# A change to a kernel

A Trainium2 kernel in Tile. Each change is traced through the code before it is run; then its result is given, and at the end why.

## The inputs

The reference program's inputs, by name, type and shape:

~~~text
x: float32 [4, 64, 64, 256]
L0_conv_in_w: float32 [256, 256]
L0_conv_in_b: float32 [256]
L0_conv_out_w: float32 [256, 256]
L0_conv_out_b: float32 [256]
L0_conv_off_w: float32 [256, 144]
L0_conv_off_b: float32 [144]
L0_conv_mask_w: float32 [256, 72]
L0_conv_mask_b: float32 [72]
L0_conv_dw_k: float32 [256, 1, 3, 3]
L0_conv_bn_g: float32 [256]
L0_conv_bn_b: float32 [256]
L0_conv_bn_m: float32 [256]
L0_conv_bn_v: float32 [256]
L1_attn_Wt: float32 [256, 32]
L1_attn_Wx: float32 [32, 256]
L1_attn_bh: float32 [32]
L1_attn_Wa: float32 [32, 1]
L1_attn_ba: float32 [1]
L1_ffn_attention_mask: float32 [8, 1, 1, 4096]
L1_ffn_wr: float32 [256, 1]
L1_ffn_br: float32 [1]
L1_ffn_w1: float32 [256, 1024]
L1_ffn_b1: float32 [1024]
L1_ffn_w2: float32 [1024, 256]
L1_ffn_b2: float32 [256]
~~~

## The kernel

This version passes the check below. Parts that the changes do not touch are left out, as marked.

~~~python
import functools
from contextlib import ExitStack, contextmanager
from types import SimpleNamespace
import concourse.bass as bass
import concourse.tile as tile
from concourse import mybir
from concourse._compat import with_exitstack
from concourse.masks import make_identity
F32 = mybir.dt.float32
R32 = mybir.dt.float32r
I32 = mybir.dt.int32
AF = mybir.ActivationFunctionType
ALU = mybir.AluOpType
AX = mybir.AxisListType
PSUM = bass.MemoryType.PSUM
P = 128
NB, H, W, C = 4, 64, 64, 256
L = H * W
NT = L // P
CC = C // P
G, K2 = 8, 9
GP = G * K2
CG = C // G
GH = G // CC
PITCH = 66
NPOS = (H + 4) * PITCH + 4
SLAB = 8
WIN = 5
QX, QY = 16, 8
WX, WY = QX + WIN - 1, QY + WIN - 1
HALF = WX // 2 * WY
RUN = ((WIN - 1) * WY + WIN) * G
SLOTS = 4
STEPS = 7 * (H // QY) * (W // QX) + 12
LEAD = 2
U = 32
QB = 512
NQ = L // QB
PVB = 8
KC = 128
REACH = 40.0
KH = 2048
FF = 1024
NSEL = L // 2 - 1
NSORT = L // 2
@with_exitstack
def layers_kernel(ctx: ExitStack, tc: tile.TileContext, a, out: bass.AP):
# ... lines 48 to 52 left out
    def scratch(name, shape, dtype=F32):
        return [nc.dram_tensor(f"{name}{n}", shape, dtype, kind="Internal").ap() for n in range(NB)]
# ... lines 55 to 58 left out
    band_d = [nc.dram_tensor(f"band{i}", [P, 2 * HALF * G], F32, kind="Internal").ap() for i in range(SLOTS)]
# ... lines 60 to 66 left out
    const = ctx.enter_context(tc.tile_pool(name="const", bufs=1))
    def load_const(pool, name, shape, src):
        t = pool.tile(shape, F32, name=name)
        nc.sync.dma_start(out=t, in_=src)
        return t
    def load_columns(pool, name, src):
        n = src.shape[0] // P
        return load_const(pool, name, [P, n, 1], src.rearrange("(k p o) -> p k o", p=P, o=1))
    def load_rows(pool, name, src):
        return load_const(pool, name, [P, src.shape[0]], src.partition_broadcast(P))
    ident = const.tile([P, P], F32, name="ident")
    make_identity(nc, ident)
    eps5 = const.tile([P, 1], F32, name="eps5")
    nc.vector.memset(eps5, 1e-5)
    one_c = const.tile([P, 1], F32, name="one_c")
    nc.vector.memset(one_c, 1.0)
    large = const.tile([P, NB], I32, name="large")
    wide = const.tile([1, NB], I32, name="wide")
    omax = const.tile([P, NB, NT], F32, name="omax")
    tmv = const.tile([P, NT, 2], F32, name="tmv")
    wr = load_rows(const, "wr", a["L1_ffn_wr"].rearrange("d o -> (d o)"))
    br = load_rows(const, "br", a["L1_ffn_br"])
    txy = const.tile([P, 2, GP], F32, name="txy")
    gi = const.tile([P, GP], F32, name="gi")
    with tc.tile_pool(name="iot", bufs=1) as iot:
        it = iot.tile([P, 3, GP], I32, name="it")
# ... lines 93 to 97 left out
    def inv_std(pool, var, n, tag):
        r = pool.tile([P, n], F32, tag=tag, name=tag)
        nc.scalar.activation(r, var, AF.Sqrt, bias=eps5)
        nc.vector.reciprocal(r, r)
        return r
    cb = ctx.enter_context(tc.tile_pool(name="cb", bufs=1))
# ... lines 104 to 106 left out
    wqk = cb.tile([P, CC, 4, U], F32, name="wqk")
    bqk = cb.tile([P, 1], F32, name="bqk")
    wa2 = cb.tile([P, 1], F32, name="wa2")
# ... lines 110 to 118 left out
    top = cb.tile([P, 1], F32, name="top")
    nshift = cb.tile([P, 1], F32, name="nshift")
# ... lines 121 to 124 left out
    sel = cb.tile([P, 2, P], F32, name="sel")
    csel = cb.tile([P, 2], F32, name="csel")
    with tc.tile_pool(name="selp", bufs=1) as sp, tc.tile_pool(name="ps_c", bufs=2, space=PSUM) as ps_c:
        wxr = load_const(sp, "wxr", [U, C], a["L1_attn_Wx"])
        for k in range(CC):
            px = ps_c.tile([P, U], F32, tag="pw", name="px")
# ... lines 131 to 134 left out
        ip = sp.tile([P, 2], I32, name="ip")
        fp = sp.tile([P, 2], F32, name="fp")
# ... lines 137 to 140 left out
        grp = sp.tile([P, 4], F32, name="grp")
        bit = sp.tile([P, P], I32, name="bit")
        bitf = sp.tile([P, P], F32, name="bitf")
        acc = sp.tile([P, P], F32, name="acc")
        for blk, (size, first, count) in enumerate(((5, 0, 4), (6, 20, 2))):
# ... lines 146 to 166 left out
            pc = ps_c.tile([P, 1], F32, tag="pw", name="pc")
# ... lines 168 to 174 left out
    below = cb.tile([P, P], F32, name="below")
# ... lines 176 to 179 left out
    ones = cb.tile([P, P], F32, name="ones")
    nc.vector.memset(ones, 1.0)
    tok = cb.tile([P, NT, 2], F32, name="tok")
    slotr = cb.tile([P, P], F32, name="slotr")
    spare = cb.tile([P, 1], F32, name="spare")
    part = cb.tile([P, 1], I32, name="part")
    nibble = cb.tile([P, 15], I32, name="nibble")
    nc.gpsimd.iota(nibble, pattern=[[1, 15]], base=1, channel_multiplier=0)
    with tc.tile_pool(name="iot2", bufs=1) as iot:
        it = iot.tile([P, NT], I32, name="it2")
# ... lines 190 to 192 left out
        it3 = iot.tile([P, P], I32, name="it3")
# ... lines 194 to 198 left out
    def rows(i):
        return slice(i * P, (i + 1) * P)
    S = SimpleNamespace(gather=True, hold=False, fills=None, left=0, tables=[], listing=True)
    @contextmanager
    def scope(*pools):
        with ExitStack() as st:
            for name, bufs, psum in pools:
                kw = {"space": PSUM} if psum else {}
                setattr(S, name, st.enter_context(tc.tile_pool(name=name, bufs=bufs, **kw)))
            yield
            for name, _, _ in pools:
                delattr(S, name)
    keep = tc.keep_in_program_order
    in_order = mybir.DependencyInfo(mybir.DependencyClass.Sync, mybir.DependencyReason.DATA)
    class Pinned:
        def __init__(self, engine):
            self.engine = engine
        def __getattr__(self, name):
            op = getattr(self.engine, name)
            return lambda *args, **kw: keep(op(*args, **kw))
    pinned = Pinned(nc.vector)
    def offsets_and_weights(images, slab):
# ... lines 221 to 223 left out
        inb2 = ca.tile([P, C], F32, name="inb2")
        inbl = ca.tile([P, C], F32, name="inbl")
        inside = ca.tile([P, PITCH + P + 1], F32, name="inside")
# ... lines 227 to 235 left out
        def by_offset(dst, both, masks):
            for o in range(2):
                nc.vector.tensor_copy(
                    dst[:, o * GP : (o + 1) * GP].rearrange("p (s g) -> p s g", g=G),
                    both.rearrange("p (g s o) -> p o s g", s=K2, o=2)[:, o],
                )
            nc.vector.tensor_copy(
                dst[:, 2 * GP :].rearrange("p (s g) -> p s g", g=G), masks.rearrange("p (g s) -> p s g", s=K2)
            )
        womr = S.a_ld.tile([P, CC, 3 * GP], F32, tag="xt", name="womr")
        nc.sync.dma_start(out=womr[:, :, : 2 * GP], in_=a["L0_conv_off_w"].rearrange("(k p) f -> p k f", p=P))
        nc.sync.dma_start(out=womr[:, :, 2 * GP :], in_=a["L0_conv_mask_w"].rearrange("(k p) f -> p k f", p=P))
        wom = ca.tile([P, CC, 3 * GP], F32, name="wom")
        for k in range(CC):
            by_offset(wom[:, k], womr[:, k, : 2 * GP], womr[:, k, 2 * GP :])
        ombr = S.a_ld.tile([P, 3 * GP], F32, tag="xt", name="ombr")
        nc.sync.dma_start(out=ombr[:, : 2 * GP], in_=a["L0_conv_off_b"].partition_broadcast(P))
        nc.sync.dma_start(out=ombr[:, 2 * GP :], in_=a["L0_conv_mask_b"].partition_broadcast(P))
        omb = ca.tile([P, 1, 3 * GP], F32, name="omb")
# ... lines 255 to 262 left out
        bnsh = ca.tile([P, CC], F32, name="bnsh")
        nc.vector.tensor_mul(bnsh, bns, bnm.rearrange("p k o -> p (k o)"))
        nc.vector.tensor_sub(bnsh, bnb.rearrange("p k o -> p (k o)"), bnsh)
        gavg = ca.tile([P, P // 8, 8], F32, name="gavg")
# ... lines 267 to 272 left out
        w5b = [ca.tile([P, slab, WIN, WY * G], F32, name=f"w5{i}") for i in range(2)]
        for w5 in w5b:
            nc.gpsimd.memset(w5, 0.0)
        diag = ca.tile([P, CC, K2, P], F32, name="diag")
# ... lines 277 to 279 left out
        def front(n):
            xn = S.a_xn.tile([P, CC, PITCH, PITCH], F32, tag="xn", name="xn")
# ... lines 282 to 286 left out
            st = S.a_sm.tile([P, CC, 8, 6], F32, tag="st", name="st")
            mv = S.a_sm.tile([P, CC, 2], F32, tag="mv", name="mv")
            gm = S.a_sm.tile([P, CC], F32, tag="gm", name="gm")
            gv = S.a_sm.tile([P, CC], F32, tag="gv", name="gv")
            gavgf = gavg.rearrange("p a b -> p (a b)")
            xts, ptfs, pgs = {}, {}, []
            def load(s):
                xts[s] = S.a_ld.tile([P, 4, C], F32, tag="xt", name="xt")
                nc.sync.dma_start(
                    out=xts[s], in_=x_d[n, s * 512 : (s + 1) * 512].rearrange("(t p) c -> p t c", p=P)
                )
            def turned(s):
# ... lines 299 to 303 left out
                for k in range(CC):
                    pt = S.a_t.tile([P, 4, P], F32, tag="pt", name="pt")
# ... lines 306 to 315 left out
            def counted(s):
                for k, ptf in enumerate(ptfs.pop(s)):
                    vec.bn_stats(st[:, k, s, :], ptf)
            def of_group(src):
                pgs.append(S.a_t.tile([P, CC], F32, tag="pt", name="pg"))
                pe.matmul(pgs[-1], gavgf, src, start=True, stop=True)
            def means():
                for k in range(CC):
                    vec.bn_aggr(mv[:, k, :], st[:, k].rearrange("p s f -> p (s f)"))
            def variances():
                vec.tensor_copy(gm, pgs[0])
                vec.tensor_sub(gv, mv[:, :, 0], gm)
                vec.tensor_mul(gv, gv, gv)
                vec.tensor_add(gv, gv, mv[:, :, 1])
            def normalised():
                gr = inv_std(S.a_sm, pgs[1], CC, "gr")
                vec.scalar_tensor_tensor(gm, gm, -1.0, gr, ALU.mult, ALU.mult)
                for k in range(CC):
                    inner = xn[:, k, 1 : 1 + H, 1 : 1 + W]
                    nc.scalar.activation(
                        inner, inner, AF.Identity, bias=gm[:, k : k + 1], scale=gr[:, k : k + 1]
                    )
# ... lines 338 to 349 left out
        for s, (one, two, three, four) in front(images[0]).items():
            for step in (one, three, two, four):
                step()
        def image(at):
# ... lines 354 to 356 left out
            def projection(s):
                for i in range(8 * s, 8 * s + 8 + s // 3):
# ... lines 359 to 361 left out
                    pm = S.a_m.tile([P, C], F32, tag="pm", name="pm")
# ... lines 363 to 369 left out
                    xt = S.a_ld.tile([P, C], F32, tag="xt1", name="xt1", bufs=3)
# ... lines 371 to 378 left out
            def pairs(i):
                q0 = LEAD + 2 * PITCH + i * P
                x2 = S.a_ld.tile([P, 2, C], F32, tag="x2", name="x2", bufs=3)
                nc.sync.dma_start(
                    out=x2.rearrange("p c e -> p (c e)"),
                    in_=bass.AP(xt_d[n].tensor, xt_d[n].offset + q0 * C, [[C, P], [1, 2 * C]]),
                )
                tb = S.a_ld.tile([P, G, 2, CG], F32, tag="tb", name="tb", bufs=2)
                nc.scalar.copy(tb.rearrange("p g c e -> p c g e"), x2.rearrange("p c (g e) -> p c g e", g=G))
                nc.scalar.dma_start(out=tabw[q0 : q0 + P], in_=tb.rearrange("p g c e -> p (g c e)"))
            x1s, raws = {}, {}
            def convolution(s):
                x1 = S.a_wk.tile([P, CC, slab * P], F32, tag="x1", name="x1")
                x1s[s] = x1
                r0 = 2 * slab * s
                for k in range(CC):
# ... lines 395 to 406 left out
                    for o in range(0, slab * P, 512):
                        pc = S.a_m.tile([P, 8, W], F32, tag="pm", name="pc")
# ... lines 409 to 418 left out
            def taps(s):
                x1 = x1s.pop(s)
                raw = S.a_wk.tile([P, slab, 3 * GP], F32, tag="raw", name="raw")
                for t in range(0, slab, 2):
                    po = S.a_m.tile([P, 2, 3 * GP], F32, tag="pm", name="po")
# ... lines 424 to 433 left out
                red = S.a_sm.tile([P, slab, G, 1], F32, tag="red", name="red")
# ... lines 435 to 439 left out
            def window(s):
# ... lines 441 to 448 left out
                hat = S.a_w1p.tile([P, 3, slab, 2 * GP], F32, tag="hat", name="hat")
# ... lines 450 to 460 left out
                for ey in range(3):
                    mxy = S.a_w1p.tile([P, 3, slab, GP], F32, tag="mxy", name="mxy")
# ... lines 463 to 481 left out
        after = {}
# ... lines 483 to 515 left out
    def positions(fl, vec):
        pp = S.ps_m.tile([P, 2, NT], F32, tag="pm", name="pp")
        nc.tensor.matmul(pp[:, 0, :], below, fl, start=True, stop=True)
        nc.tensor.matmul(pp[:, 1, :], ones, fl, start=True, stop=True)
        before = [S.two.tile([P, NT], F32, tag=f"bf{i}", name=f"bf{i}") for i in range(2)]
# ... lines 521 to 530 left out
    def list_tokens(n):
        fl = S.two.tile([P, NT], F32, tag="fl", name="fl")
# ... lines 533 to 538 left out
        pl = S.ps_m.tile([P, 2], F32, tag="pm", name="pl")
        for i in range(NT):
            if i % 2 == 0:
                oh = S.sb.tile([P, 2, P], F32, tag="oh", name="oh")
# ... lines 543 to 547 left out
        ls = S.two.tile([P, 2], F32, tag="ls", name="ls")
        nc.vector.tensor_copy(ls, pl)
        uf = S.smp.tile([P, 1], F32, tag="uf", name="uf")
# ... lines 551 to 554 left out
    def exact_rows(n, uf, out_rows):
        ui = S.smp.tile([P, 1], I32, tag="ui", name="ui")
        nc.vector.tensor_copy(ui, uf)
        rf = S.smp.tile([P, 1], F32, tag="rf", name="rf")
        nc.vector.tensor_scalar(rf, uf, float(L - 1), None, ALU.min)
        ri = S.smp.tile([P, 4], I32, tag="rii", name="rii")
# ... lines 561 to 565 left out
        hw = S.smp.tile([P, 2], F32, tag="hw", name="hw")
        nc.vector.tensor_copy(hw, ri[:, 2:4])
        rw = S.dn.tile([P, 3 * GP], F32, tag="rw", name="rw")
# ... lines 569 to 572 left out
        xr = S.sb.tile([P, C], F32, tag="xre", name="xre", bufs=1)
# ... lines 574 to 578 left out
        pos = S.dn.tile([P, 2, GP], F32, tag="pos", name="pos")
# ... lines 580 to 585 left out
        ti = S.dn.tile([P, 2, GP], I32, tag="tii", name="tii")
        fl = S.dn.tile([P, 2, GP], F32, tag="flo", name="flo")
        gt = S.dn.tile([P, 2, GP], F32, tag="gtt", name="gtt")
# ... lines 589 to 598 left out
        wg = S.dn.tile([P, GP, 2, 2], F32, tag="wg", name="wg")
# ... lines 600 to 604 left out
        so = S.dn.tile([P, G, CG], F32, tag="so", name="so")
        for g in range(G):
            ga = S.dn.tile([P, K2, 2, 2, CG], F32, tag="ga", name="ga")
# ... lines 608 to 627 left out
        pt = S.ps_m.tile([P, CC, P], F32, tag="pm", name="pso")
# ... lines 629 to 631 left out
        sT = S.dn.tile([P, CC, P], F32, tag="sT", name="sT")
        nc.vector.tensor_copy(sT, pt)
        yield True
        pm = S.ps_m.tile([P, C], F32, tag="pm", name="pme")
        for k in range(CC):
            nc.tensor.matmul(pm, sT[:, k, :], outw[:, k, :], start=(k == 0), stop=(k == CC - 1))
        tt = S.dn.tile([P, C], F32, tag="tte", name="tte")
# ... lines 639 to 641 left out
    def put_rows(n, ui, tt):
        nc.gpsimd.indirect_dma_start(
            out=t_d[n], out_offset=bass.IndirectOffsetOnAxis(ap=ui, axis=0), in_=tt, in_offset=None
        )
    def sample_image(n, deep=1):
        S.left = STEPS
        exact, single, held = [], None, {}
# ... lines 649 to 652 left out
        def at(i):
            ty, tx = divmod(i, W // QX)
            return slice(QY * ty, QY * (ty + 1)), slice(QX * tx, QX * (tx + 1)), QY * ty, QX * tx
        def weights(i):
            ys, xs, _, _ = at(i)
            slot = band_d[i % SLOTS]
            pitch = 2 * HALF * G
            nc.sync.dma_start(
                out=bass.AP(slot.tensor, slot.offset, [[QX * pitch + G, QY], [pitch + WY * G, QX], [1, RUN]]),
                in_=wc_d[n].rearrange("(y x) c -> y x c", x=W)[ys, xs],
            )
            for b in range(2):
                wq = held[i, "w", b] = S.dn.tile([P, HALF * G], F32, tag="wq", name="wq", bufs=3)
                nc.sync.dma_start(out=wq, in_=slot[:, b * HALF * G : (b + 1) * HALF * G])
        def places(i):
            ys, xs, y0, x0 = at(i)
            for b in range(2):
                xw = held[i, "x", b] = S.dn.tile([P, C], F32, tag="xw", name="xw", bufs=4)
                q0 = LEAD + y0 * PITCH + x0 - 1 + b * WX // 2
                nc.sync.dma_start(
                    out=xw[:HALF],
                    in_=bass.AP(xt_d[n].tensor, xt_d[n].offset + q0 * C, [[C, WX // 2], [PITCH * C, WY], [1, C]]),
                )
            xr = held[i, "r"] = S.dn.tile([P, C], F32, tag="xr", name="xr", bufs=2)
            nc.sync.dma_start(out=xr, in_=x_d[n].rearrange("(y x) c -> y x c", x=W)[ys, xs])
            keep(nc.gpsimd.tensor_add(xr, xr, outb))
        def turned(i, f, b):
            pt = S.ps_m.tile([P, 4, P], F32, tag="pm", name="ptq")
            wq = held[i, "w", b].rearrange("p (q g) -> p g q", g=G)
            for g in range(4):
                keep(nc.tensor.transpose(pt[:HALF, g, :], wq[:, 4 * f + g, :], ident))
            def drain():
                wt = held[i, "t", f, b] = S.dn.tile([P, 4 * P], F32, tag="wt", name="wt", bufs=4)
                keep(nc.vector.tensor_copy(wt[:HALF], pt[:HALF].rearrange("p g q -> p (g q)")))
            return drain
        def summed(i, f):
            pm = S.ps_m.tile([P, P], F32, tag="pm", name="pmq")
# ... lines 690 to 697 left out
            def drain():
                if f == 0:
                    held[i, "a"] = S.dn.tile([P, CC, P], F32, tag="ac", name="ac", bufs=2)
                keep(nc.vector.tensor_copy(held[i, "a"][:, f, :], pm))
            return drain
        def sent(i):
            po = S.ps_m.tile([P, C], F32, tag="pm", name="poq")
            ac = held.pop((i, "a"))
            for f in range(CC):
                keep(nc.tensor.matmul(po, ac[:, f, :], outw[:, f, :], start=(f == 0), stop=(f == CC - 1)))
            def drain():
                ys, xs, _, _ = at(i)
                xr = held.pop((i, "r"))
                keep(nc.vector.tensor_add(xr, po, xr))
                nc.sync.dma_start(out=t_d[n][:L].rearrange("(y x) c -> y x c", x=W)[ys, xs], in_=xr)
            return drain
# ... lines 714 to 722 left out
        drains = []
        def fill(op):
            drains.append(op[0](*op[1:]) if op else lambda: None)
        for k, op in enumerate(order):
# ... lines 727 to 750 left out
        S.left = 0
    def sample_any(n):
# ... lines 753 to 755 left out
        ):
            cur = S.two.tile([P, 1], F32, tag="cur", name="cur")
# ... lines 758 to 764 left out
    def normalise(v, mv):
        r = inv_std(S.two, mv[:, :, 1], NT, "lnr")
        for i in range(NT):
            nc.vector.tensor_scalar(
                v[:, i, :C], v[:, i, :C], mv[:, i, 0:1], r[:, i : i + 1], ALU.subtract, ALU.mult
            )
    def row_stats(mv, row, vec=nc.vector):
        st = S.sb.tile([P, 6], F32, tag="st", name="st2")
        vec.bn_stats(st, row)
        vec.bn_aggr(mv, st)
    def load_tokens(v, src):
        for s in range(8):
            nc.sync.dma_start(
                out=v[:, 4 * s : 4 * s + 4, :C],
                in_=src[s * 512 : (s + 1) * 512].rearrange("(t p) c -> p t c", p=P),
            )
    def transpose4(dst, src, vec=nc.vector):
        pt = S.ps_d.tile([P, CC, 512], F32, tag="d", name="ptt")
        for k in range(CC):
            for t in range(4):
                nc.tensor.transpose(pt[:, k, t * P : (t + 1) * P], src[:, t, k * P : (k + 1) * P], ident)
        vec.tensor_copy(dst, pt)
    def attention_prep(n, v, vec):
# ... lines 788 to 790 left out
        mv = S.two.tile([P, NT, 2], F32, tag="mv", name="mv1")
# ... lines 792 to 796 left out
        nm = S.two.tile([P, NT], F32, tag="lnm", name="lnm")
# ... lines 798 to 801 left out
        least = S.two.tile([P, 8], F32, tag="least", name="least")
        pqs, mms, pks = {}, {}, {}
        def units(s):
            vT = S.rp.tile([P, CC, 512], F32, tag="r", name="vT")
            transpose4(vT, v[:, 4 * s : 4 * s + 4, :], vec)
            pqs[s] = S.ps_n.tile([P, 512], F32, tag="n", name="pq")
            for k in range(CC):
                nc.tensor.matmul(
                    pqs[s], wqk[:, k].rearrange("p j u -> p (j u)"), vT[:, k, :],
                    start=(k == 0), stop=(k == CC - 1),
                )
        def below_zero(s):
            mms[s] = S.sb.tile([P, 512], F32, tag="mm", name="mm", bufs=1)
            vec.tensor_scalar(mms[s], pqs.pop(s), bqk, 0.0, ALU.add, ALU.min)
        def feature(pk, name):
            full = S.rp.tile([P, 2, 512], F32, tag="r", name=f"{name}l")
            high = S.rp.tile([P, 2, 512], F32, tag="r", name=f"{name}h")
            S.tables.append(nc.scalar.activation(full, pk, AF.Exp))
            S.tables.append(nc.scalar.activation(high.bitcast(R32), pk, AF.Exp))
            return full, high
        def put(five, six, t, o):
            for blk, dsts in enumerate((five, six)):
                for dst in dsts:
                    nc.scalar.dma_start(out=dst[:, o], in_=t[:, blk, :])
        def products(s):
            mm = mms.pop(s)
            for which, half in (("k", slice(2 * U, 4 * U)), ("q", slice(0, 2 * U))):
                pk = S.ps_d.tile([P, 2, 512], F32, tag="d", name="pk")
                for blk in range(2):
                    nc.tensor.matmul(pk[:, blk, :], sel[half, blk, :], mm[half], start=True, stop=True)
                pks[s, which] = pk
                fes[s, which] = feature(pk, which)
        k5, k6 = (d[n].rearrange("(h s) g c -> h (s g) c", h=3) for d in (k5_d, k6_d))
        q5, q6, n5, n6 = (d[n].rearrange("(h s) g c -> h (s g) c", h=2) for d in (q5_d, q6_d, n5_d, n6_d))
        def halves(s):
# ... lines 837 to 842 left out
            nl = S.rp.tile([P, 2, 512], F32, tag="r", name="nl")
            nh = S.rp.tile([P, 2, 512], F32, tag="r", name="nh")
# ... lines 845 to 851 left out
        def rests(s):
            o = slice(s * 512, (s + 1) * 512)
            put((k5[1],), (k6[1],), fes.pop((s, "k"))[0], o)
            put((q5[1],), (q6[1],), fes.pop((s, "q"))[0], o)
            put((n5[1],), (n6[1],), fes.pop((s, "n"))[0], o)
# ... lines 857 to 876 left out
        ls = S.two.tile([P, 1], F32, tag="lsm", name="lsm")
        vec.tensor_reduce(ls, least, AX.X, ALU.min)
        pl = S.ps_n.tile([1, P], F32, tag="n", name="plm")
        nc.tensor.matmul(pl, ls, ident, start=True, stop=True)
        lo = S.two.tile([1, 2], F32, tag="lo", name="lo")
# ... lines 882 to 886 left out
    def attention(n, v, beside):
        load = keep(nc.scalar.preload_act_table_set("natural_log_exp_and_others"))
        for ins in S.tables[-24:]:
            tc.add_manual_dep(load.ins, ins.ins.name, in_order, reason="table of functions")
        S.tables.clear()
        qs, ks = {}, {}
        def slot():
            return S.qp.tile([P, 512], F32, tag="q", name="qf")
        def queries(q, which, pair):
            o = slice(q * QB, (q + 1) * QB)
            for g in (2 * pair - 2, 2 * pair - 1):
                t = qs[q, which, g] = slot()
                if pair < 3:
                    for half in range(2):
                        nc.sync.dma_start(
                            out=t[2 * U * half : 2 * U * (half + 1)], in_=(q5_d, n5_d)[which][n][:, g, o]
                        )
                else:
                    nc.sync.dma_start(out=t, in_=(q6_d, n6_d)[which][n][:, g - 4, o])
        def keys(b):
# ... lines 907 to 909 left out
            kf = S.kp.tile([P, 8, KC], F32, tag="kf", name="kf")
# ... lines 911 to 920 left out
        def product(dst, b, which, g):
            moving = qs[b // NT, which, g].bitcast(R32)
            blocks = (g,) if g < 4 else (g, g + 2)
            for i, blk in enumerate(blocks):
                keep(nc.tensor.matmul(
                    dst, ks[b][:, blk, :].bitcast(R32), moving, start=(i == 0), stop=(i == len(blocks) - 1)
                ))
        def below_line(b, pair):
            d = S.ps_d.tile([P, 2, 512], F32, tag="d", name="d")
            for j in range(2):
                product(d[:, j, :], b, 0, 2 * pair - 2 + j)
            if pair == 3 and b % NT == NT - 1 and b + 1 < nb:
                for which, p in ((0, 3), (1, 1), (1, 2)):
                    queries(b // NT + 1, which, p)
            return d
        def above_line(b, pair, j):
            nn = S.ps_n.tile([P, 512], F32, tag="n", name="nn")
            product(nn, b, 1, 2 * pair - 2 + j)
            if pair == 3 and j == 1 and b % NT == NT - 1 and b + 1 < nb:
                queries(b // NT + 1, 1, 3)
            return nn
        def quotient(r, nn, j):
            keep(nc.vector.tensor_tensor(r[:, j, :], nn, r[:, j, :], ALU.mult))
        ets, acc, pend, due, rest, late = {}, {}, [], [], [], [0]
        def weigh(b):
            keep(nc.scalar.activation(ets[b], ets[b], AF.Exp))
            if b % PVB == PVB - 1:
                pend.extend((b - PVB + 1, j, h) for j in range(4) for h in range(4))
        def gather_values():
            if not pend:
                return
            b0, j, h = pend.pop(0)
            q, k0 = divmod(b0, NT)
            if h == 0:
                pv_t = S.ps_v.tile([P, C + 1], F32, tag="pv", name="pv")
                acc["pv"] = pv_t
            pv = acc["pv"]
            hp = PVB // 4
            for i in range(h * hp, (h + 1) * hp):
                keep(nc.tensor.matmul(
                    pv, ets[b0 + i][:, rows(j)], v[:, k0 + i, :], start=(i == 0), stop=(i == PVB - 1)
                ))
            if h == 3:
                due.append((q, k0, j, pv))
        def hand_over():
            if not due:
                if rest:
                    if len(rest) == late[0]:
                        late[0] -= 1
                    rest.pop(0)()
                return
            q, k0, j, pv = due.pop(0)
            if j == 0 and k0 == 0:
                ac_t = S.ap.tile([P, 4, C + 1], F32, tag="acv", name="acv")
                acc["sum"] = ac_t
            ac = acc["sum"]
            if k0 == 0:
                keep(nc.vector.tensor_copy(ac[:, j, :], pv))
            else:
                keep(nc.vector.tensor_add(ac[:, j, :], ac[:, j, :], pv))
            if k0 == NT - PVB:
                i = 4 * q + j
                tr = S.sb.tile([P, C], F32, tag="tr", name="tr", bufs=4)
                nc.sync.dma_start(out=tr, in_=t_d[n][rows(i)])
                t2 = S.sb.tile([P, C], F32, tag="tt", name="t2", bufs=4)
                def divide():
                    es = S.sb.tile([P, 1], F32, tag="es", name="es")
                    keep(nc.vector.reciprocal(es, ac[:, j, C:]))
                    keep(nc.vector.scalar_tensor_tensor(t2, ac[:, j, :C], es, tr, ALU.mult, ALU.add))
                    nc.sync.dma_start(out=t2_d[n][rows(i)], in_=t2)
                rest.insert(len(rest) - late[0], divide)
                rest.append(lambda: row_stats(tmv[:, i, :], t2, pinned))
                late[0] += 1
        nb = NQ * NT
        for which, p in ((0, 2), (0, 1), (0, 3), (1, 1), (1, 2), (1, 3)):
            queries(0, which, p)
        for b in range(2):
            keys(b)
        second = 0.0
        rs, ds, ns = {}, {}, {}
        def emit(op, b):
            nonlocal second
            p = int(op[1]) if op[1:2].isdigit() else 0
            if op[0] == "D":
                ds[b, p] = below_line(b, p)
            elif op[0] == "N":
                ns[b, op] = above_line(b, p, "ab".index(op[2]))
            elif op[0] == "L":
                rs[b, p] = S.rp.tile([P, 2, 512], F32, tag="r", name="r")
                keep(nc.scalar.activation(rs[b, p], ds.pop((b, p)), AF.Ln))
            elif op[0] == "E":
                keep(nc.scalar.activation(rs[b, p], rs[b, p], AF.Exp, scale=-1.0))
            elif op[0] == "m":
                quotient(rs[b, p], ns.pop((b, "N" + op[1:])), "ab".index(op[2]))
            elif op == "s12":
                keep(nc.gpsimd.tensor_tensor(rs[b, 1], rs[b, 1], rs[b, 2], ALU.add))
            elif op == "s3a":
                keep(nc.gpsimd.tensor_tensor(rs[b, 1][:, 0], rs[b, 1][:, 0], rs[b, 3][:, 0], ALU.add))
            elif op == "s3b":
                keep(nc.vector.tensor_add(rs[b, 1][:, 1], rs[b, 1][:, 1], rs[b, 3][:, 1]))
            elif op == "sum":
                et = S.ep.tile([P, 512], F32, tag="et", name="et")
                keep(nc.vector.tensor_add(et, rs[b, 1][:, 0], rs[b, 1][:, 1]))
                ets[b] = et
            elif op == "W":
                weigh(b)
            elif op[0] == "V":
                gather_values()
            elif op == "out":
                hand_over()
            elif op == "side":
                emit("fill", b)
                for side in beside:
                    next(side, None)
            elif op == "fill":
                while S.fills:
                    S.fills.pop(0)()
            elif op == "again":
                second += max(S.left / max(nb - 6 - b, 1) - 1, 0)
                if second >= 1:
                    second = min(second - 1, 1)
                    emit("side", b)
        order = [
            [("L2", 0), ("L1", 0), ("E2", 0), ("E1", 0), ("L3", 0), ("E3", 0), ("W", 2)],
            [("N1a", 1), ("D2", 0), ("N1b", 1), ("Va", 3), ("N2a", 1), ("D1", 0), ("N2b", 1), ("N3a", 1), ("Vb", 3),
             ("D3", 0), ("N3b", 1), ("fill", 0)],
            [("m1a", 1), ("m1b", 1), ("m2a", 1), ("side", 0), ("s3b", 2), ("again", 1), ("m2b", 1), ("sum", 2),
             ("m3a", 1), ("m3b", 1), ("out", 3)],
            [("s12", 1), ("s3a", 1)],
        ]
        needs = {
            "L": ["D{p}"], "E": ["L{p}"], "m": ["E{p}", "N{p}{h}"], "s12": ["m1a", "m1b", "m2a", "m2b"],
            "s3a": ["s12", "m3a"], "s3b": ["s12", "m3b"], "sum": ["s3a", "s3b"], "W": ["sum"], "V": ["W"],
            "out": ["Vb"], "fill": ["side"],
        }
        rings = {
            "D": (2, lambda op, b: [("L" + op[1], b)]),
            "N": (2, lambda op, b: [("m" + op[1:], b)]),
            "L": (6, lambda op, b: [{"1": ("sum", b), "2": ("s12", b), "3": ("s3b", b)}[op[1]]]),
        }
        used = {k: [] for k in rings}
        lanes = [[] for _ in order]
        done = set()
        def ready(op, b):
            p = op[1:2]
            for need in needs.get(op, needs.get(op[0], [])):
                if (need.format(p=p, h=op[2:]), b) not in done:
                    return False
            if op == "Va" and b and ("out", b - 1) not in done:
                return False
            if op[0] in rings and len(used[op[0]]) >= rings[op[0]][0]:
                size, ends = rings[op[0]]
                return all(end in done for end in ends(*used[op[0]][-size]))
            return True
        S.fills = []
        for step in range(nb + 4):
            if step < nb and step % NT == NT // 2 and step // NT + 1 < NQ:
                queries(step // NT + 1, 0, 2)
                queries(step // NT + 1, 0, 1)
            keys(step + 2)
            for lane, ops in zip(lanes, order):
                lane.extend((op, step - lag) for op, lag in ops if 0 <= step - lag < nb)
            while True:
                went = False
                for lane in lanes:
                    while lane and ready(*lane[0]):
                        op, b = lane.pop(0)
                        emit(op, b)
                        done.add((op, b))
                        if op[0] in rings:
                            used[op[0]].append((op, b))
                        went = True
                if not went:
                    break
        assert not any(lanes)
        while pend or due or rest:
            hand_over()
            for _ in range(4):
                gather_values()
        emit("fill", nb)
        S.fills = None
        for side in beside:
            for _ in side:
                pass
    def attention_any(n):
        num = nc.values_load(wide[0:1, n : n + 1], min_val=0, max_val=2)
        with tc.If(num > 0), scope(
            ("one", 1, 0), ("two", 2, 0), ("sb", 2, 0), ("thp", 4, 0), ("ps_a", 1, 1), ("ps_d", 1, 1), ("ps_m", 2, 1)
        ):
            wt4 = S.one.tile([P, CC, 4, U], F32, name="wt4")
            wx4 = S.one.tile([P, CC, 4, U], F32, name="wx4")
            bh4 = S.one.tile([P, 1], F32, name="bh4")
            wa4 = S.one.tile([P, 1], F32, name="wa4")
# ... lines 1114 to 1119 left out
            wsel = S.one.tile([P, 8, U], F32, name="wsel")
# ... lines 1121 to 1127 left out
            v = S.one.tile([P, NT, C], F32, name="va")
            load_tokens(v, t_d[n])
            mv = S.two.tile([P, NT, 2], F32, tag="mv", name="mva")
# ... lines 1131 to 1133 left out
            kT = S.one.tile([P, L], F32, name="kT")
            for s in range(8):
                vT = S.two.tile([P, CC, 512], F32, tag="vT", name="vTa")
                transpose4(vT, v[:, 4 * s : 4 * s + 4, :])
                pk = S.ps_m.tile([P, 512], F32, tag="pm", name="pka")
# ... lines 1139 to 1144 left out
            al = S.one.tile([P, L], F32, name="al")
            cur = S.one.tile([P, 1], F32, name="cura")
            nc.vector.tensor_copy(cur, part)
            with tc.For_i(0, NT, 1):
                ui = S.two.tile([P, 1], I32, tag="uia", name="uia")
                nc.vector.tensor_copy(ui, cur)
                nc.vector.tensor_scalar(cur, cur, float(P), None, ALU.add)
                tr = S.sb.tile([P, C], F32, tag="tra", name="tra")
# ... lines 1153 to 1155 left out
                m1 = S.two.tile([P, 2], F32, tag="m1", name="m1")
                row_stats(m1, tr)
                r1 = inv_std(S.two, m1[:, 1:2], 1, "r1")
                vq = S.sb.tile([P, C], F32, tag="vq", name="vq")
                nc.vector.tensor_scalar(vq, tr, m1[:, 0:1], r1, ALU.subtract, ALU.mult)
                pt = S.ps_m.tile([P, CC, P], F32, tag="pm", name="pta")
                for k in range(CC):
                    nc.tensor.transpose(pt[:, k, :], vq[:, rows(k)], ident)
                vqT = S.sb.tile([P, CC, P], F32, tag="vqT", name="vqT")
                nc.vector.tensor_copy(vqT, pt)
                pq = S.ps_m.tile([P, P], F32, tag="pm", name="pqa")
# ... lines 1167 to 1171 left out
                qb = S.sb.tile([P, U], F32, tag="qb", name="qb")
# ... lines 1173 to 1176 left out
                mx = S.sb.tile([P, 8], F32, tag="mx", name="mx")
                for h in range(L // KH):
                    pa = [S.ps_a.tile([P, 512], F32, tag=f"pa{c}", name=f"pa{c}") for c in range(4)]
                    for s in range(8):
                        for cg in range(4):
                            q = 8 * cg + s
                            th = S.thp.tile([P, KH], F32, tag="th", name="th")
# ... lines 1184 to 1197 left out
                nm = S.sb.tile([P, 1], F32, tag="nm", name="nm")
                nc.vector.tensor_reduce(nm, mx, AX.X, ALU.max, negate=True)
                es = S.sb.tile([P, 1], F32, tag="es", name="esa")
                nc.scalar.activation(al, al, AF.Exp, bias=nm, accum_out=es)
                nc.vector.reciprocal(es, es)
                pv = S.ps_a.tile([P, C], F32, tag="pa0", name="pva")
                for b in range(8):
                    pt = S.ps_m.tile([P, 4, P], F32, tag="pm", name="pe")
                    for c in range(4):
                        nc.tensor.transpose(pt[:, c, :], al[:, rows(4 * b + c)], ident)
                    eT = S.sb.tile([P, 4, P], F32, tag="eT", name="eT")
# ... lines 1209 to 1214 left out
                t2 = S.sb.tile([P, C], F32, tag="t2a", name="t2a")
# ... lines 1216 to 1222 left out
    def kth_largest(wa, vec):
        junk = S.one.tile([P, 15, NT], F32, name="kjunk")
        def total(part, n):
            pc = S.ps_m.tile([P, n], F32, tag="pm", name="pcn")
            nc.tensor.matmul(pc, ones, part, start=True, stop=True)
            return pc
        part = S.two.tile([P, 15], F32, tag="kp", name="kpart")
        vec.tensor_scalar(junk[:, 0, :], wa, 0.0, None, ALU.is_ge, ALU.add, accum_out=part[:, 0:1])
        sg = S.one.tile([P, 3], F32, name="ksg")
# ... lines 1232 to 1234 left out
        x = S.one.tile([P, 1, NT], F32, name="kx")
        vec.tensor_scalar(x[:, 0, :], wa, sg[:, 2:3], None, ALU.mult)
        th = S.one.tile([P, 1], I32, name="kth")
        vec.memset(th, 0)
        for shift in range(28, -1, -4):
            m = 7 if shift == 28 else 15
            cand = S.two.tile([P, 15, 1], I32, tag="kc", name="kcand")
# ... lines 1242 to 1246 left out
            part = S.two.tile([P, 15], F32, tag="kp", name="kpart")
            vec.tensor_reduce(part[:, :m], junk[:, :m], AX.X, ALU.add)
            fl = S.two.tile([P, 15], F32, tag="kf", name="kflag")
            dg = S.two.tile([P, 1], F32, tag="kd", name="kdigit")
# ... lines 1251 to 1253 left out
            di = S.two.tile([P, 1], I32, tag="ki", name="kdi")
# ... lines 1255 to 1257 left out
        res = S.one.tile([P, 1], F32, name="kres")
        vec.tensor_scalar(res, th.bitcast(F32), sg[:, 2:3], None, ALU.mult)
        return res
    def feed_forward(n, vec):
        v = S.one.tile([P, NT, C + 4], F32, tag="big", name="v2")
# ... lines 1263 to 1267 left out
        tdot = S.one.tile([P, NT], F32, name="tdot")
        for i in range(NT):
            pr = S.sb.tile([P, C], F32, tag="tte", name="pr")
# ... lines 1271 to 1274 left out
        nm = S.one.tile([P, NT], F32, name="nmf")
        vec.scalar_tensor_tensor(nm, tmv[:, :, 0], -1.0, r, ALU.mult, ALU.mult)
        sw = S.one.tile([P, 1], F32, name="sumwr")
        vec.tensor_reduce(sw, wr, AX.X, ALU.add)
        wa = S.one.tile([P, NT], F32, name="wa")
        part2 = S.one.tile([P, NT], F32, name="part2")
# ... lines 1281 to 1283 left out
        r1 = S.one.tile([P, NT], F32, name="r1f")
# ... lines 1285 to 1287 left out
        th = yield from kth_largest(wa, vec)
        gt = S.one.tile([P, NT], F32, name="gtf")
        eq = S.one.tile([P, NT], F32, name="eqf")
        cg = S.one.tile([P, 1], F32, name="cgf")
        vec.tensor_scalar(gt, wa, th, None, ALU.is_gt, ALU.add, accum_out=cg)
        vec.tensor_scalar(eq, wa, th, None, ALU.is_equal)
        pg = S.ps_m.tile([P, 1], F32, tag="pm", name="pgt")
        nc.tensor.matmul(pg, ones, cg, start=True, stop=True)
        need = S.one.tile([P, 1], F32, name="need")
# ... lines 1297 to 1301 left out
        other = S.one.tile([P, NT], F32, name="otherf")
# ... lines 1303 to 1306 left out
        ri = S.one.tile([P, NT], I32, name="rif")
# ... lines 1308 to 1318 left out
        for i in range(NT):
            if i % 2 == 0:
                base = S.sb.tile([P, 2, C], F32, tag="base", name="base", bufs=3)
# ... lines 1322 to 1329 left out
        big = S.one.tile([P, NT * (C + 4)], F32, tag="big", name="big")
        nh, nx, nv = FF // P * 512, 4 * (C + 4), 4 * C
        hT = big[:, :nh].rearrange("p (f q) -> p f q", q=512)
        held = {}
        def chunk(s):
# ... lines 1335 to 1341 left out
            for ins in put:
                tc.add_manual_dep(get.ins, ins.name, in_order, reason="rows in order")
            si = S.two.tile([P, 4], I32, tag="si", name="si")
# ... lines 1345 to 1349 left out
            xT = S.row.tile([P, CC, 512], F32, tag="vT", name="xT")
# ... lines 1351 to 1359 left out
        for s in range(NSORT // 512):
            xs, vs, si, xT = held.pop(s)
            for f in range(FF // P):
                ph = S.ps_m.tile([P, 512], F32, tag="pm", name="ph")
# ... lines 1364 to 1367 left out
            for t in range(4):
                py = S.ps_m.tile([P, C], F32, tag="pm", name="py")
# ... lines 1370 to 1384 left out
    with scope(("one", 1, 0)):
        edge = 2 * (PITCH + 1) * C
        zm = S.one.tile([P, 2 * HALF * G], F32, name="zm")
# ... lines 1388 to 1395 left out
        for slot in band_d:
# ... lines 1397 to 1402 left out
        S.listing = S.gather = False
# ... lines 1404 to 1412 left out
    for n in range(NB):
        with scope(("att", 1, 0), ("smp", 2, 0), ("dn", 1, 0)):
            v = S.att.tile([P, NT, C + 1], F32, name="v")
            sampling = sample_image(n + 1) if n + 1 < NB else iter(())
            S.gather, S.hold = False, True
            with scope(
                ("one", 1, 0), ("two", 2, 0), ("sb", 2, 0), ("row", 2, 0), ("rp", 11, 0),
                ("ps_d", 2, 1), ("ps_n", 1, 1), ("ps_m", 3, 1),
            ):
                main = feed_forward(n - 1, pinned) if n else iter(())
                prep = attention_prep(n, v, pinned)
                if n:
# ... lines 1425 to 1427 left out
                    )
                else:
                    turns = "o" * 10 + "s" + "os" * 24
                for turn in turns:
# ... lines 1432 to 1436 left out
            with scope(
                ("two", 2, 0), ("sb", 2, 0), ("ep", 2 * PVB + 1, 0), ("rp", 6, 0), ("ap", 1, 0), ("qp", 16, 0), ("kp", 4, 0),
# ... lines 1439 to 1442 left out
        if n + 1 < NB:
            sample_any(n + 1)
    with scope(("one", 1, 0), ("two", 2, 0), ("sb", 3, 0), ("row", 2, 0), ("ps_d", 2, 1), ("ps_m", 4, 1)):
        for _ in feed_forward(NB - 1, nc.vector):
            pass
_INS = [
# ... lines 1449 to 1454 left out
_OUTS = [((NB, H, W, C), "float32")]
def kernel(**inputs):
# ... lines 1457 to 1463 left out
    for name in _INS:
        v = _np.ascontiguousarray(inputs[name])
        arrays[f"in_{name}_dram"] = v
        args[name] = nc.dram_tensor(
# ... lines 1468 to 1470 left out
    for i, (shape, dtype) in enumerate(_OUTS):
        dt = _mybir.dt.from_np(_np.dtype(dtype))
        outs.append(nc.dram_tensor(f"out_{i}_dram", shape, dt, kind="ExternalOutput").ap())
# ... lines 1474 to 1478 left out
~~~

## The check

Each version is built for the chip and then run in the instruction-level simulator with its race detector on. The run must end, and the outputs must be finite and agree with the reference within bounds. A version can fail by a data race, a semaphore race, a deadlock, NaN or inf, wrong values, a read of memory that it has not written, or a refusal by the build. The simulator fills memory that was never written with NaN and refuses most reads of bytes that still belong to an earlier tile. Tile gives a tile its slot at its first write; tiles of one tag take their slots in the order in which the code first writes them, while other ready work may be reordered; a deadlock over slots is found when the kernel is built.

## Change 1, to the kernel above

~~~diff
--- before.py
+++ after.py
@@ -946,8 +946,8 @@
             keep(nc.scalar.activation(ets[b], ets[b], AF.Exp))
             if b % PVB == PVB - 1:
                 pend.extend((b - PVB + 1, j, h) for j in range(4) for h in range(4))
-        def gather_values():
-            if not pend:
+        def gather_values(b):
+            if not pend or pend[0][0] + PVB > b + 1:
                 return
             b0, j, h = pend.pop(0)
             q, k0 = divmod(b0, NT)
@@ -1006,7 +1006,7 @@
             elif op[0] == "N":
                 ns[b, op] = above_line(b, p, "ab".index(op[2]))
             elif op[0] == "L":
-                rs[b, p] = S.rp.tile([P, 2, 512], F32, tag="r", name="r")
+                rs[b, p] = S.rp.tile([P, 2, 512], F32, tag=f"r{p}", name=f"r{p}", bufs=3 if p == 1 else 2)
                 keep(nc.scalar.activation(rs[b, p], ds.pop((b, p)), AF.Ln))
             elif op[0] == "E":
                 keep(nc.scalar.activation(rs[b, p], rs[b, p], AF.Exp, scale=-1.0))
@@ -1020,12 +1020,12 @@
                 keep(nc.vector.tensor_add(rs[b, 1][:, 1], rs[b, 1][:, 1], rs[b, 3][:, 1]))
             elif op == "sum":
                 et = S.ep.tile([P, 512], F32, tag="et", name="et")
-                keep(nc.vector.tensor_add(et, rs[b, 1][:, 0], rs[b, 1][:, 1]))
+                keep(nc.gpsimd.tensor_tensor(et, rs[b, 1][:, 0], rs[b, 1][:, 1], ALU.add))
                 ets[b] = et
             elif op == "W":
                 weigh(b)
             elif op[0] == "V":
-                gather_values()
+                gather_values(b)
             elif op == "out":
                 hand_over()
             elif op == "side":
@@ -1035,18 +1035,12 @@
             elif op == "fill":
                 while S.fills:
                     S.fills.pop(0)()
-            elif op == "again":
-                second += max(S.left / max(nb - 6 - b, 1) - 1, 0)
-                if second >= 1:
-                    second = min(second - 1, 1)
-                    emit("side", b)
         order = [
-            [("L2", 0), ("L1", 0), ("E2", 0), ("E1", 0), ("L3", 0), ("E3", 0), ("W", 2)],
-            [("N1a", 1), ("D2", 0), ("N1b", 1), ("Va", 3), ("N2a", 1), ("D1", 0), ("N2b", 1), ("N3a", 1), ("Vb", 3),
-             ("D3", 0), ("N3b", 1), ("fill", 0)],
-            [("m1a", 1), ("m1b", 1), ("m2a", 1), ("side", 0), ("s3b", 2), ("again", 1), ("m2b", 1), ("sum", 2),
-             ("m3a", 1), ("m3b", 1), ("out", 3)],
-            [("s12", 1), ("s3a", 1)],
+            [("L1", 1), ("L2", 1), ("E1", 1), ("E2", 1), ("L3", 1), ("W", 3), ("E3", 1)],
+            [("N1a", 1), ("N1b", 1), ("D3", 1), ("Va", 4), ("N2a", 1), ("D1", 0), ("N2b", 1), ("Vb", 4), ("N3a", 1),
+             ("D2", 0), ("N3b", 1), ("fill", 0)],
+            [("m1a", 1), ("m1b", 1), ("m2a", 1), ("m2b", 1), ("m3a", 1), ("m3b", 1), ("out", 4), ("side", 0), ("s3b", 1)],
+            [("s12", 1), ("s3a", 1), ("sum", 1)],
         ]
         needs = {
             "L": ["D{p}"], "E": ["L{p}"], "m": ["E{p}", "N{p}{h}"], "s12": ["m1a", "m1b", "m2a", "m2b"],
@@ -1056,24 +1050,28 @@
         rings = {
             "D": (2, lambda op, b: [("L" + op[1], b)]),
             "N": (2, lambda op, b: [("m" + op[1:], b)]),
-            "L": (6, lambda op, b: [{"1": ("sum", b), "2": ("s12", b), "3": ("s3b", b)}[op[1]]]),
+            "L1": (3, lambda op, b: [("sum", b)]),
+            "L2": (2, lambda op, b: [("s12", b)]),
+            "L3": (2, lambda op, b: [("s3a", b), ("s3b", b)]),
         }
         used = {k: [] for k in rings}
         lanes = [[] for _ in order]
         done = set()
+        def ring(op):
+            return op if op in rings else op[0]
         def ready(op, b):
             p = op[1:2]
-            for need in needs.get(op, needs.get(op[0], [])):
+            for need in needs.get(op) or needs.get(op[0], []):
                 if (need.format(p=p, h=op[2:]), b) not in done:
                     return False
             if op == "Va" and b and ("out", b - 1) not in done:
                 return False
-            if op[0] in rings and len(used[op[0]]) >= rings[op[0]][0]:
-                size, ends = rings[op[0]]
-                return all(end in done for end in ends(*used[op[0]][-size]))
+            if ring(op) in rings and len(used[ring(op)]) >= rings[ring(op)][0]:
+                size, ends = rings[ring(op)]
+                return all(end in done for end in ends(*used[ring(op)][-size]))
             return True
         S.fills = []
-        for step in range(nb + 4):
+        for step in range(nb + 5):
             if step < nb and step % NT == NT // 2 and step // NT + 1 < NQ:
                 queries(step // NT + 1, 0, 2)
                 queries(step // NT + 1, 0, 1)
@@ -1087,8 +1085,8 @@
                         op, b = lane.pop(0)
                         emit(op, b)
                         done.add((op, b))
-                        if op[0] in rings:
-                            used[op[0]].append((op, b))
+                        if ring(op) in rings:
+                            used[ring(op)].append((op, b))
                         went = True
                 if not went:
                     break
@@ -1096,7 +1094,7 @@
         while pend or due or rest:
             hand_over()
             for _ in range(4):
-                gather_values()
+                gather_values(nb)
         emit("fill", nb)
         S.fills = None
         for side in beside:
@@ -1435,7 +1433,7 @@
                         pass
             S.gather, S.hold = True, False
             with scope(
-                ("two", 2, 0), ("sb", 2, 0), ("ep", 2 * PVB + 1, 0), ("rp", 6, 0), ("ap", 1, 0), ("qp", 16, 0), ("kp", 4, 0),
+                ("two", 2, 0), ("sb", 2, 0), ("ep", 2 * PVB + 1, 0), ("rp", 1, 0), ("ap", 1, 0), ("qp", 16, 0), ("kp", 4, 0),
                 ("ps_d", 2, 1), ("ps_n", 2, 1), ("ps_v", 1, 1), ("ps_m", 1, 1),
             ):
                 attention(n, v, [sampling])
~~~

### Trace

1. The diff, hunk by hunk.
- `gather_values(b)` gains the guard `pend[0][0] + PVB > b + 1`. It touches `pend` and the `pv` bank.
- The `L` tiles move from tag `r` (6 slots) to tags `r1` (3), `r2` (2) and `r3` (2), 4096 bytes each.
- `sum` moves from the Vector engine to GpSimd.
- `again` goes, and the four lanes get new orders and lags.
- `rings` is split into `L1`, `L2` and `L3`, with a helper `ring(op)`.
- The loop runs to `nb + 5`, the tail calls `gather_values(nb)`, and pool `rp` defaults to 1.

2. Do the name lookups still resolve? `needs.get("L1")` is None, so `needs["L"]` applies. `s12`, `s3a`, `s3b` and `sum` have their own entries, and `side` gets `[]`. `ring("L2")` is `L2`, `ring("N1a")` is `N`, and `ring("sum")` is `s`, which is in no ring. `used` is built from `rings`, so all keys exist. `second` is still assigned before `emit` declares it nonlocal. These resolve.

3. Middle step s, everything earlier drained.
- Round 1: lane 0 emits L1(s-1) (three back, sum(s-4), done), L2(s-1), E1, E2, then stops at L3. Lane 1 emits N1a, N1b, D3(s-1) (two back is D1(s-1), and L1(s-1) has just gone), Va(s-4), then stops at N2a. Lane 2 emits m1a, m1b.
- Round 2: L3, W(s-3), E3. Then N2a, D1(s) (two back D2(s-1), L2 done), N2b, Vb(s-4). Then m2a, m2b and s12.
- Round 3: N3a, D2(s) (two back D3(s-1), L3 done), N3b. Then m3a, m3b, out(s-4), side, s3b(s-1). Then s3a, sum(s-1).
- Round 4: fill(s).

All lanes empty. The last work is lag 4 of b=255 at step 259, inside `range(261)`, so `assert not any(lanes)` holds.

4. First steps. Step 0 emits D1(0), D2(0), side(0), fill(0). Step 1 emits L1(0), L2(0), E1, E2, N1a(0), N1b(0), D3(0). `ks[0]` and `ks[1]` come from the calls before the loop. No ring is full too early.

5. Can an `r` slot be retaken before its last reader? r1(b) takes the slot of r1(b-3), last read by sum(b-3), emitted at step b-2, while L1(b) comes at b+1. r2(b) follows s12(b-2). r3(b) follows s3a(b-2) and s3b(b-2). The last readers are `rs[b, 1][:, 0], rs[b, 1][:, 1]`, `rs[b, 2]` and `rs[b, 3][:, j]`. Every reader precedes the new first write, so no slot cycle arises.

6. Is the moved `sum` legal? Both inputs and `et` are fp32 in SBUF; the Trainium skill's GPSIMD page forbids only PSUM there. The preceding Pool writer s3a uses the same partitions, hence the same cores, and s3b writes half 1 on the Vector engine; Tile orders both reads.

7. `ep`, 17 slots. et(17) takes et(0). Group 0 pops two items per b from b=7 on, so item 12, the last to read et(0) and et(1), goes at Va(13), step 17. sum(17) is emitted at step 18, round 3. et(24) takes et(7), whose last reader is Vb(14) at step 18; sum(24) is at step 25. No early retake.

8. What does the guard do? W(s-3) now goes in round 2, ahead of Vb(s-4), so without it Vb(6) would find group 0 and start `pv` one half early. With it, 0+8 > 7 returns at b=6, and 8 > 8 is false at b=7. Then h=0,1 go at b=7, h=2,3 at b=8, out(8) copies, and Va(9) waits for out(8). The one `ps_v` buffer keeps its reader ahead of the next writer.

9. Tail. Va(255) and Vb(255) pop two of group 248. The loop then calls with 256: 256 > 257 is false, so it never sticks. One pass emits h=2, h=3 and then h=0 of the next `pv` before the drain of the first. The earlier lane order also sent Vb(s-3) in round 3 and W(s-2) in round 4, so two pops were likewise left over. The drain depends only on matmuls already emitted, and the next `pv` write waits for the drain, so there is no cycle.

10. Queries, 16 slots. D3(31) is now at step 32, before D1(32). It reads `qs[0, 0, 4]` and `qs[0, 0, 5]`, then loads (1; 0,3), (1; 1,1), (1; 1,2) into slots whose last readers have been emitted. D2(31) and D1(31) went at step 31, and D3(31) has just gone. N3b(31) loads (1; 1,3) into slots whose last readers were emitted by the same step. D1(32) reads tiles loaded at step 16. D3(32) comes at step 33, after its load.

11. Keys, 4 slots. `keys(s+2)` retakes slot s-2, whose last readers D3(s-2) and N3b(s-2) were emitted at step s-1. The guard for large b lies in left-out lines of `keys`.

12. PSUM: 4 + 2 + 1 + 1 banks, unchanged. The `s3b` and `m` ops read at most one PSUM operand each.

13. `side` still runs 256 times against `STEPS` = 236. The term 236/250 - 1 in `again` was below zero at the start, and the closing loop over `beside` drains any remainder.

14. SBUF bytes per partition. v 32896, ep 34816, r 28672, acv 4128, qp 32768, kp 16384, tr and tt 8192, giving 157856. Printed `dn` tags: 27904 for the window work and 12000 for `exact_rows`, giving 197760. const about 3328; cb about 7200 if `outw` and `outb` are 2048 and 1024; smp 320; small sb tiles 128. That makes about 208736. `xre` adds 1024, giving 209760. The limit is about 208 KiB. If `list_tokens` also runs inside this scope, `oh` (2048) and the `two` tiles (832) bring about 212640, close to the limit. Where it runs is in left-out lines of `sample_image`, and `outw` is unprinted too, so the total cannot be settled. The name `S.listing` suggests that listing is kept to chosen phases.

15. Weighing. The schedule drains at every step, outside the tail every retaken slot has its readers ahead, and the guard matches the new W/V order. The riskiest new access is the `et` write from GpSimd, closed by the 17-slot count in step 7. The open risk is 4096 more bytes in a tight scope, a build refusal if it strikes. The forecast is a pass.

Verdict before the run: it passes the check (chance of passing: 71 in 100).

### Result

The version passed the check. It also gave the right result on a Trainium2 chip.

## Why change 1 passed

A near version deadlocked:

~~~text
DeadlockException: Deadlock detected!
Tile xr_9844 (needed by I-9845, InstDMACopy from kernel.py::677) is waiting for a slot of tag 'xr' (without tag= or offset=, a tile's tag is its name) of pool 'dn' (bufs=2); all of that tag's slots are held by xr_8886, xr_9367.
Tile ga_10119 (needed by I-10122, InstDMACopy from kernel.py::610) is waiting for a slot of tag 'ga' (without tag= or offset=, a tile's tag is its name) of pool 'dn' (bufs=1); all of that tag's slots are held by ga_9164.
[cut]
~~~

From that version to this one:

~~~diff
--- before.py
+++ after.py
@@ -947,6 +947,6 @@
             if b % PVB == PVB - 1:
                 pend.extend((b - PVB + 1, j, h) for j in range(4) for h in range(4))
-        def gather_values():
-            if not pend:
+        def gather_values(b):
+            if not pend or pend[0][0] + PVB > b + 1:
                 return
             b0, j, h = pend.pop(0)
@@ -1026,5 +1026,5 @@
                 weigh(b)
             elif op[0] == "V":
-                gather_values()
+                gather_values(b)
             elif op == "out":
                 hand_over()
@@ -1095,5 +1095,5 @@
             hand_over()
             for _ in range(4):
-                gather_values()
+                gather_values(nb)
         emit("fill", nb)
         S.fills = None
~~~

The easiest place to break is the single `pv` slot. The new lanes emit W(7) in round 2 of step 10, just before Vb(6). Without the guard, Vb(6) pops h=0, so h=3 falls on Va(8). Vb(8) then opens the next `pv` before out(8) has drained the first.

`keep` fixes the order on each engine. TensorE has Vb(8) ahead of N3a(11); the Vector engine has m3a(11) ahead of out(8). Vb(8) waits for out(8), which is behind m3a(11), which needs N3a(11), which is behind Vb(8): a cycle.

`pend[0][0] + PVB > b + 1` makes Vb(6) return. Then, inside the step loop, h=3 always falls on a Vb, and `("out", b - 1) not in done` holds the next Va until the drain is emitted. This rule comes from the code.

The near version differs only in this guard and its argument, and the build reported a deadlock. The printed message names `xr_9844` and `ga_10119`, likely work stalled behind the cycle; it is cut and does not name `pv`.

Before the change, Vb(s-3) was emitted before W(s-2), which kept the phase.

The trace in hindsight. The forecast was right. Step 8 decided it: it ran the guard and the `out` gate correctly, but left "one half early" unfollowed and never reached the TensorE/Vector cycle. Step 15 therefore called the `et` write the riskiest access; the near run points at `pv`.

Step 9: "two pops were likewise left over" is false. Of group 248's 16 items two are popped and fourteen remain, in both versions. Its pass also emits h=1 of the next `pv`, as `range(4)` says. The tail is safe because no N or m op stands between.

Steps 11 and 14 rested on left-out lines; the pass settles that the pools fit and the keys suffice.

To carry over. When pinned lanes are reordered around a one-slot PSUM tile, check on which op each accumulation ends, and whether the next tile's first write can precede the drain while that drain is queued behind work needing later matmuls.
